# A change to a kernel

A Trainium2 kernel in raw Bass. Each change is traced through the code before it is run; then its result is given, and at the end why.

## The inputs

From the reference program:

~~~python
kernel_name = 'mk_gps_d1_gnn_r16_8e442d'
~~~

The reference program's inputs, by name, type and shape:

~~~text
x: float32 [3125, 256]
src: int32 [50000]
dst: int32 [50000]
edge_type_3: int32 [50000]
L0_gnn_conv_w: float32 [3, 3, 256, 256]
L0_gnn_gru_wih: float32 [3, 768, 256]
L0_gnn_gru_whh: float32 [3, 768, 256]
L0_gnn_gru_bih: float32 [3, 768]
L0_gnn_gru_bhh: float32 [3, 768]
L0_gnn_ln_gamma: float32 [256]
L0_gnn_ln_beta: float32 [256]
L0_mix_Wqkv: float32 [768, 256]
L0_mix_bqkv: float32 [768]
L0_mix_Wproj: float32 [256, 256]
L0_mix_bproj: float32 [256]
L0_mix_temperature: float32 [1, 8, 1, 1]
L0_ffn_Wg: float32 [256, 8]
L0_ffn_bg: float32 [8]
L0_ffn_W1: float32 [8, 256, 1024]
L0_ffn_b1: float32 [8, 1024]
L0_ffn_W2: float32 [8, 1024, 256]
L0_ffn_b2: float32 [8, 256]
~~~

## The kernel

This version passes the check below. Parts that the changes do not touch are left out, as marked.

~~~python
import concourse.bass as bass
from concourse import mybir
from contextlib import ExitStack
import math
F32 = mybir.dt.float32
F16 = mybir.dt.float16
BF16 = mybir.dt.bfloat16
I16 = mybir.dt.int16
I32 = mybir.dt.int32
ALU = mybir.AluOpType
ACT = mybir.ActivationFunctionType
AX = mybir.AxisListType
N, C, E = 3125, 256, 50000
STEPS, TYPES = 3, 3
P = 128
KC = C // P
PT = 112
TILES = 28
NP = PT * TILES
# ... lines 20 to 26 stand in the diff
EROWS = E // P
EREST = E - EROWS * P
EB = 4
NCH = EB * P
BATCH = 2
NB = (EROWS + BATCH) // BATCH
MB = NB - 1
FIRST = NCH - NB * BATCH
SLABS = 12
NU = TYPES * KC
# ... lines 37 to 43 stand in the diff
ND = HD // 2 + 1
QUAD = P // HD
PLACES = ND + 1
PIECES = ((0, 5), (5, 9), (9, 13), (13, ND))
VD = HD + 1
SC = float(HD) ** 0.25
XPT, HID = 8, 1024
HC = HID // P
ST = 2 * P
SLOTS = (2 * NP // ST + XPT) * ST
HALF = TILES // 2
TPAD, XPAD = 16, 4
SPARE = NP
def diagonal(j):
    return j % PLACES if j % PLACES == ND else ND - 1 - j % PLACES
def counted(eng, sem, base):
    count = [0]
    def step(ins):
        count[0] += 1
        ins.then_inc(sem, 1)
        eng.wait_ge(sem, base + count[0])
        return count[0]
    return step
def scoped(nc, ctx):
    mine = []
    def sem(name):
        mine.append(nc.alloc_semaphore(name))
        return mine[-1]
    def give_back():
# ... lines 73 to 76 left out
def gps_layer_kernel(nc, A):
    def sb(name, shape, dt=F32):
        return nc.alloc_sbuf_tensor(name, shape, dt)
    sem = nc.alloc_semaphore
    out = A["out"]
    table0 = nc.dram_tensor("xn_rows", [NP, 2 * C], F16).ap()
    tables = [table0] + [nc.dram_tensor(f"h_rows{s}", [TYPES * NP, 2 * C], F16).ap() for s in (1, 2)]
# ... lines 84 to 89 left out
    keys = sb("keys", [P, NB * BATCH])
# ... lines 91 to 95 left out
    shift = sb("shift", [P, 1])
    iota_keys = sb("iota_keys", [P, NKEY], F16)
# ... lines 98 to 100 left out
    iota_d = sb("iota_d", [P, DT], I32)
    with nc.Block() as block:
        @block.gpsimd
        def _(e):
# ... lines 105 to 109 left out
            e.iota(iota_d[:, :], [[1, DT]], base=0, channel_multiplier=0).then_inc(s_c, 1)
        @block.vector
        def _(e):
            e.wait_ge(s_c, 3)
            for t in range(TYPES):
                e.tensor_scalar(iota_keys[:, t * DT:(t + 1) * DT], iota_d[:, :], TYPEKEY * t, None, ALU.add).then_inc(cdve, 1)
            e.wait_ge(cdve, 3)
    edges = {"keys": keys, "bases": bases, "main_at": main_at, "shift": shift, "idx0": idx0, "idx1": idx1, "tab": tab}
    landed = [nc.alloc_semaphore(f"g_landed{r}") for r in range(SLABS)]
    with nc.sbuf_tensor("xnT", [P, KC, NP], F32) as xnT:
        ring = xnT[:, :, :].rearrange("p k n -> p (k n)").bitcast(F16)[:, 0:SLABS * BATCH * 2 * C].rearrange("p (r b c) -> p r b c", r=SLABS, b=BATCH)
        with nc.sbuf_tensor("acc_mix", [PT, TILES, C], F32) as acc:
            mix(nc, A, acc, xnT, ident, ones, acc_rows, edges, table0, hT0, ring, landed)
        gnn(nc, A, tables, [hT0] + hTs, idx0, idx1, keys, bases, main_at, shift, tab, iota_keys, ident, acc_rows, xf, ring, landed)
    ffn(nc, A, acc_rows, ident, ones, xf, out)
def mix(nc, A, acc, xnT, ident, ones, acc_rows, edges, rows_to, cols_to, ring, landed):
    q_cols = nc.dram_tensor("q_cols", [KC, P + P // 2, NP], F32).ap()
    with ExitStack() as ctx:
        def sb(name, shape, dt=F32):
            return ctx.enter_context(nc.sbuf_tensor(f"mix_{name}", shape, dt))
# ... lines 130 to 134 left out
        mix_answers(nc, A, acc, q_cols, K, acc_rows, edges["idx0"], rows_to, ring, landed)
def turned_queries(q_cols, u, a, b):
    q = q_cols[u % KC]
    return bass.AP(q.tensor, q.offset + 4 * a * NP + u // KC * GW, [[NP, P], [4 * NP, b - a], [1, GW]])
# ... lines 139 to 141 left out
def mix_moments(nc, A, acc, xnT, ident, ones, q_cols, K, edges, rows_to, cols_to):
    with ExitStack() as ctx:
        sem = scoped(nc, ctx)
        def sb(name, shape, dt=F32):
            return ctx.enter_context(nc.sbuf_tensor(f"mk_{name}", shape, dt))
        def ps(name, shape):
            return ctx.enter_context(nc.psum_tensor(f"mk_{name}", shape, F32))
# ... lines 149 to 185 left out
        gm = [room[0:PT, i * 4 * C:(i + 1) * 4 * C].bitcast(F16).rearrange("p (t c) -> p t c", t=4) for i in range(2)]
# ... lines 187 to 194 left out
        low3 = line[:, 3 * NB:3 * NB + NB * BATCH]
        late, most = (line[:, 1200 + 16 * i:1200 + 16 * i + n] for i, n in ((0, NG), (1, 5)))
        most_i = line[:, 1232:1233].bitcast(I32)
        pm = [ps(f"pm{i}", [P, 512]) for i in range(5)]
        ptt = ps("ptt", [P, 2, KC, PT])
        pkv = [ps(f"pkv{b}", [P, 2 * C]) for b in range(2)]
        S = {n: sem(f"mk_{n}") for n in ("in", "w_in", "bq2", "zero", "mask", "wq", "set", "biased", "bq_in", "bq_sum", "bq", "q_sum", "q_out", "q_norm", "q_root", "q_dve", "q_spread", "q_new",
                                         "kv", "sq", "v", "ss", "root", "small", "ext", "wrap", "linear", "feat", "mm", "sums", "turned", "factor", "out")}
# ... lines 203 to 209 left out
        keys, bases, main_at, shift, idx0, idx1, tab = (edges[n] for n in ("keys", "bases", "main_at", "shift", "idx0", "idx1", "tab"))
        pt = [pm[i][:, :].rearrange("p (b q) -> p b q", b=EB) for i in range(3)]
        pl = [pkv[i][0:1, :] for i in range(2)]
        pb, pf = pm[3][:, 0:NB * BATCH], pm[4][:, 8:9]
# ... lines 214 to 222 left out
            e.dma_start(ei[0:n, k, 3, :], a[3 * P * P:EROWS * P].rearrange("(r q) -> r q", q=P)).then_inc(e_in, 16)
            e.dma_start(ei[n:n + 1, k, 3, 0:EREST], a[EROWS * P:E].rearrange("(r q) -> r q", r=1)).then_inc(e_in, 16)
        def dve_edges(e):
            step = counted(e, e_d, 0)
            e.wait_ge(e_in, 16 * 15)
            step(e.tensor_copy(ef[:, :, :, :], ei[:, :, :, :]))
            step(e.tensor_scalar(inside[:, :, :], ef[:, 1, :, :], float(N), None, ALU.is_lt))
            step(e.scalar_tensor_tensor(out=target[:, :, :], in0=ef[:, 1, :, :], scalar=1.0, in1=inside[:, :, :], op0=ALU.add, op1=ALU.mult))
            step(e.tensor_scalar(target[:, :, :], target[:, :, :], -1.0, -1.0, ALU.add, ALU.max))
            e.tensor_copy(rows[:, 0, :, :], ef[:, 0, :, :]).then_inc(e_row, 1)
            e.scalar_tensor_tensor(out=rows[:, 1, :, :], in0=ef[:, 2, :, :], scalar=float(NP), in1=ef[:, 0, :, :], op0=ALU.mult, op1=ALU.add).then_inc(e_row, 1)
            step(e.scalar_tensor_tensor(out=ef[:, 2, :, :], in0=ef[:, 2, :, :], scalar=TYPEKEY, in1=target[:, :, :], op0=ALU.mult, op1=ALU.add))
            step(e.tensor_scalar(inside[:, :, :], target[:, :, :], 0.0, None, ALU.is_ge))
            step(e.scalar_tensor_tensor(out=ef[:, 2, :, :], in0=ef[:, 2, :, :], scalar=1.0, in1=inside[:, :, :], op0=ALU.add, op1=ALU.mult))
            e.tensor_scalar(rows[:, 2, :, :], ef[:, 2, :, :], -1.0, None, ALU.add).then_inc(e_row, 1)
            e.tensor_reduce(lim[:, 1, :], target[:, :, :], AX.X, ALU.max).then_inc(e_lim, 1)
            step(e.tensor_scalar(ef[:, 1, :, :], inside[:, :, :], -float(2 * NODST), float(2 * NODST), ALU.mult, ALU.add))
            step(e.tensor_tensor(target[:, :, :], target[:, :, :], ef[:, 1, :, :], ALU.add))
            e.tensor_reduce(lim[:, 0, :], target[:, :, :], AX.X, ALU.min).then_inc(e_lim, 1)
            e.wait_ge(e_t, 2)
            e.tensor_copy(idx0[:, :], pt[0][:, :, :].rearrange("p a b -> p (a b)")).then_inc(e_row, 1)
            e.tensor_copy(idx1[:, :], pt[1][:, :, :].rearrange("p a b -> p (a b)")).then_inc(e_row, 1)
            e.wait_ge(e_pl, 2)
            step(e.tensor_reduce(low[:, :], pl[0][:, FIRST:NCH].rearrange("a (b c) -> a b c", c=BATCH), AX.X, ALU.min))
            step(e.tensor_reduce(high[:, :], pl[1][:, FIRST:NCH].rearrange("a (b c) -> a b c", c=BATCH), AX.X, ALU.max))
            step(e.tensor_scalar(low[:, :], low[:, :], float(NP), None, ALU.min))
            e.tensor_copy(low3[:, :].rearrange("a (b c) -> a b c", c=BATCH), low[:, :].unsqueeze(2).to_broadcast([1, NB, BATCH])).then_inc(e_low, 1)
            step(e.tensor_copy(bases[:, :], low[:, :]))
            step(e.tensor_tensor(span[:, :], high[:, :], low[:, :], ALU.subtract))
# ... lines 252 to 260 stand in the diff
                step(e.tensor_scalar(late[:, g:g + 1], late[:, g:g + 1], float(node_at(g)), None, ALU.is_ge))
            step(e.tensor_scalar(late[:, NG - 1:NG], most[:, 0:1], float(DT), None, ALU.is_ge))
            step(e.tensor_reduce(most[:, 2:3], late[:, :], AX.X, ALU.max))
            step(e.tensor_scalar(most[:, 4:5], most[:, 2:3], NULL, None, ALU.mult))
            e.sem_inc(e_flag, 1)
            step(e.tensor_scalar(most[:, 1:2], most[:, 1:2], 1.0, None, ALU.add))
            step(e.tensor_scalar(most[:, 3:4], most[:, 2:3], float(NB - 1), 1.0, ALU.mult, ALU.add))
            step(e.tensor_copy(tab[:, 0:1], most[:, 1:2]))
            step(e.tensor_copy(tab[:, 1:2], most[:, 3:4]))
            step(e.tensor_scalar(low[:, :], low[:, :], most[:, 4:5], float(NP), ALU.add, ALU.min))
            step(e.tensor_copy(main_at[:, :], low[:, :]))
            e.wait_ge(e_pf, 1)
            step(e.tensor_copy(shift[:, :], pf[:, :]))
            e.wait_ge(e_t, 3)
            e.wait_ge(e_pb, 1)
            step(e.tensor_copy(keys[:, :], pt[2][:, :, :].rearrange("p a b -> p (a b)")[:, FIRST:NCH]))
            step(e.tensor_tensor(keys[:, :], keys[:, :], pb[:, :], ALU.subtract))
        def pe_edges(e):
            e.wait_ge(e_row, 3)
            e.wait_ge(e_io, 2)
            for k in range(3):
                for b in range(EB):
                    last = e.matmul(pt[k][:, EB - 1 - b, :], rows[:, k, b, :], anti[:, :], start=True, stop=True)
                last.then_inc(e_t, 1)
            e.wait_ge(e_lim, 2)
            for k in range(2):
                for b in range(EB):
                    last = e.matmul(pl[k][:, (EB - 1 - b) * P:(EB - b) * P], lim[:, k, b:b + 1], anti[:, :], start=True, stop=True)
                last.then_inc(e_pl, 1)
# ... lines 290 to 341 left out
        with nc.Block() as block:
# ... lines 343 to 565 left out
            def _(e):
# ... lines 567 to 593 left out
                def factors():
                    step(e.tensor_tensor(factor[:, :, 0:QUAD], temp[:, :].rearrange("p (m h) -> p m h", h=QUAD), same_head[:, :].unsqueeze(1).to_broadcast([P, KC, QUAD]), ALU.mult))
                    step(e.tensor_reduce(own[:, :], factor[:, :, 0:QUAD], AX.X, ALU.add))
                    step(e.tensor_tensor(tsq[:, :], own[:, :], own[:, :], ALU.mult))
                    step(e.tensor_scalar(factor[:, :, 0:ND], tsq[:, :].unsqueeze(2).to_broadcast([P, KC, ND]), 1.0 / 16, None, ALU.mult))
# ... lines 599 to 603 left out
                    for r in (0, 64):
                        step(e.tensor_copy(unit[r:r + VD, :], ident[r:r + VD, r:r + VD]))
                        step(e.tensor_copy(spread_e[r:r + VD, :, :].rearrange("p (a q) e -> p a q e", q=2)[:, :, r // 64, :], ident[r:r + VD, r + 1:r + VD].unsqueeze(1).to_broadcast([VD, 2, HD])))
                    step(e.tensor_copy(K["window"][:, 0:P // 2], ident[:, P // 2:P]))
                    step(e.tensor_copy(K["window"][:, P // 2:P + P // 2], ident[:, :]))
                def inverse_norm(g):
# ... lines 610 to 613 left out
                    q(e.tensor_copy(qx[:, :, :, :], qr[:, :, :].rearrange("p t (m h) -> p (t m) h", h=QUAD).unsqueeze(2).to_broadcast([PT, 4 * KC, HD, QUAD])))
# ... lines 615 to 633 left out
                def extend(i):
# ... lines 635 to 639 left out
                    e.tensor_tensor(ext[i % 2][0:n, :, 0:HD], pkv[i % 2][0:n, 0:C].rearrange("p (h d) -> p h d", h=HEADS),
                                    ss[i % 2][0:n, 2, :].unsqueeze(2).to_broadcast([n, HEADS, HD]), ALU.mult).then_inc(S["ext"], 1)
                def features(i, h):
# ... lines 643 to 646 left out
                    turned = bass.AP(x[0:n, :, :].tensor, x[0:n, h:h + 1, :].offset, [list(a[0]), [E, 2], [1, ND], [1, HD]])
# ... lines 648 to 651 left out
                    ins = e.tensor_tensor(F[i % 2][0:n, h:h + 2, 0:ND * HD].rearrange("p h (d j) -> p h d j", d=ND),
                                          x[0:n, h:h + 2, 0:HD].unsqueeze(2).to_broadcast([n, 2, ND, HD]), turned, ALU.mult)
# ... lines 654 to 701 left out
                for m in range(3):
                    a, b = 15 * m, min(15 * m + 15, KC * PLACES)
                    e.wait_ge(S["turned"], m + 1)
                    e.tensor_tensor(M[:, a:b, :], pm[m][:, 0:(b - a) * VD].rearrange("p (j e) -> p j e", e=VD), f[:, a:b].unsqueeze(2).to_broadcast([P, b - a, VD]), ALU.mult).then_inc(S["factor"], 1)
                e.wait_ge(S["factor"], 3)
                e.tensor_tensor(W[:, 0:PLACES, :, :], M[:, 0:PLACES, 1:VD].unsqueeze(2).to_broadcast([P, PLACES, QUAD, HD]),
                                same_head[:, :].unsqueeze(1).unsqueeze(3).to_broadcast([P, PLACES, QUAD, HD]), ALU.mult)
# ... lines 709 to 714 left out
def mix_answers(nc, A, acc, q_cols, K, acc_rows, idx0, rows_from, ring, landed):
    with ExitStack() as ctx:
        sem = scoped(nc, ctx)
        def sb(name, shape, dt=F32):
            return ctx.enter_context(nc.sbuf_tensor(f"ma_{name}", shape, dt))
        def ps(name, shape):
            return ctx.enter_context(nc.psum_tensor(f"ma_{name}", shape, F32))
# ... lines 722 to 724 left out
        R = [K["R0"]] + [sb(f"R{i}", [P, ND, GW]) for i in range(1, RING)]
# ... lines 726 to 732 left out
        py = [ps(f"py{b}", [P, GW]) for b in range(2)]
        pz, pden = ps("pz", [P, GW]), ps("pden", [P, GW])
        po = [ps(f"po{b}", [PT, 2, C]) for b in range(2)]
        S = {n: sem(f"ma_{n}") for n in ("in", "T", "same", "small", "feat", "square", "z", "G", "den", "den_out", "inv", "y", "final", "po", "added", "parked")}
        r_in = [[sem(f"ma_r_in{i}{p}") for p in range(len(PIECES))] for i in range(RING)]
        with nc.Block() as block:
            @block.sync
            def _(e):
                def park(g):
                    e.wait_ge(S["added"], 2 * g + 2)
# ... lines 743 to 759 left out
            def _(e):
                for b in range(SLABS):
                    for c in range(BATCH):
                        o = FIRST + (b + 1) * BATCH + c
                        e.indirect_dma_start(ring[:, b, c, :], None, rows_from, bass.IndirectOffsetOnAxis(ap=idx0[:, o:o + 1], axis=0)).then_inc(landed[b], 16)
                for b in range(SLABS):
                    e.wait_ge(landed[b], 16 * BATCH)
            @block.tensor
            def _(e):
                def project(g):
                    e.wait_ge(S["in"], 16)
                    e.wait_ge(S["final"], KC * (g + 1))
                    for b in range(2):
                        if g:
                            e.wait_ge(S["added"], 2 * (g - 1) + b + 1)
# ... lines 775 to 830 left out
            def _(e):
                step = counted(e, S["small"], 0)
                e.tensor_copy(all_same[:, :, :], K["same_head"][:, :].unsqueeze(2).to_broadcast([P, QUAD, HD])).then_inc(S["same"], 1)
                def table(m):
                    x = K["window"][:, :]
                    near = bass.AP(x.tensor, x.offset, [list(x.ap[0]), [1, P], [4, ND]])
                    step(e.tensor_tensor(pairs[:, :, :], near, M[:, m * PLACES:m * PLACES + ND, 0].unsqueeze(1).to_broadcast([P, P, ND]), ALU.mult))
# ... lines 838 to 842 left out
                def add(g):
                    for b in range(2):
                        e.wait_ge(S["po"], 2 * g + b + 1)
                        r = acc[:, 4 * g + 2 * b:4 * g + 2 * b + 2, :]
                        e.tensor_tensor(r, r, po[b][:, :, :], ALU.add).then_inc(S["added"], 1)
# ... lines 848 to 878 left out
def halves(n):
    if n < TYPES * NG * (STEPS - 1):
        return SIZES[n // TYPES % NG] // (2 * PT)
    return SIZES[n - TYPES * NG * (STEPS - 1)] // (2 * PT)
def halves_before(n):
    return sum(halves(i) for i in range(n))
def least_batches(g):
    x = (NP - node_at(g)) / N
    return MB if g == NG - 1 else min(MB, math.ceil(MB * (1 - math.sqrt(1 - x))) + SURE + (KEPT if g else 0))
def gate_plan():
    def landed(b):
        return LANDS * (b + 1) + ARRIVES
    plan, done, t = [], 0, LEAD
    for p in range(GPU * UNITS + 1):
        g, at = p // (GPU * NU), p % (GPU * NU)
        if g < NG and at == 0:
            while done < least_batches(g):
                t = max(t, landed(done)) + COUNTS
                done += 1
        elif done < MB:
            behind = least_batches(min(g + 1, NG - 1)) - done >= GPU * NU - at
            if landed(done) + (0 if behind else SLACK) <= t:
                t += COUNTS
                done += 1
        plan.append(done)
        t += GATES * SIZES[min(g, NG - 1)] / GW
    return plan
NG = len(SIZES)
UNITS = NG * NU
PLAN = gate_plan()
def batches_before(p):
    return PLAN[p] if p >= 0 else 0
def batches_needed(g):
    return MB if g == NG - 1 else PLAN[GPU * NU * g] - (KEPT if g else 0)
def gnn(nc, A, tables, cols, idx0, idx1, keys, bases, main_at, shift, tab, iota_keys, ident, acc_rows, xf, ring, landed):
    with ExitStack() as ctx:
        sem = scoped(nc, ctx)
        def sb(name, shape, dt=F32):
            return ctx.enter_context(nc.sbuf_tensor(f"g_{name}", shape, dt))
        def ps(name, shape):
            return ctx.enter_context(nc.psum_tensor(f"g_{name}", shape, F32))
        wc = sb("wc", [P, TYPES, KC, 3 * C])
# ... lines 921 to 927 stand in the diff
        pre_at = sb("pre_at", [1, NB], I32)
        pre_now = sb("pre_now", [1, 1], I32)
        pre_idx = sb("pre_idx", [P, BATCH], I32)
        hT = [sb(f"hT{i}", [P, TYPES, KC, GW]) for i in range(2)]
        hn = sb("hn", [P, TYPES, KC, GW])
        rT, zT, t1, nT, dT = (sb(name, [P, GW]) for name in ("rT", "zT", "t1", "nT", "dT"))
        rows16 = [sb(f"rows16{i}", [PT, 4, 2 * C], F16) for i in range(2)]
        base = sb("base", [P, KC, GW])
        levels = sb("levels", [PT, 4, C])
        parked = rows16[0][:, :, :].bitcast(F32)
        scales = rows16[1][:, :, :].bitcast(F32)
        stat = sb("stat", [PT, 2, 6])
# ... lines 940 to 946 stand in the diff
                                        "dz", "hnew", "turn", "rows_hi", "rows_lo", "hsum", "zero", "scales", "moments", "spread", "levelled", "outer", "final", "rank", "product", "weights")}
        h_in = [sem(f"g_h_in{i}") for i in range(2)]
        w_type = [sem(f"g_w_type{t}") for t in range(TYPES)]
        row_store = [sem(f"g_row_store{i}") for i in range(2)]
        base_in = [sem(f"g_base_in{i}") for i in range(2)]
        parked_in = [sem(f"g_parked_in{i}") for i in range(2)]
        out_store = [sem(f"g_out_store{i}") for i in range(2)]
        col_store = [sem(f"g_col_store{t}") for t in range(TYPES)]
        V = [{n: sem(f"g{s}_pre_{n}") for n in ("idx", "paced", "onehot", "batch", "added", "now", "seen", "set", "done")} for s in range(STEPS)]
        pre_landed = [nc.alloc_semaphore(f"g{s}_pre_landed") for s in range(STEPS)]
        ROWS = TYPES * NG // 2
        ROW_HALVES = halves_before(TYPES * NG * (STEPS - 1))
        ENDS = [(g, b, NU * (g + 1) + 3 * b) for g in range(NG) for b in range(halves(TYPES * NG * (STEPS - 1) + g))]
        def last(s):
            return s == STEPS - 1
        def width(g):
            return SIZES[g]
        def place(q):
            return q // UNITS, q // NU % NG, q % NU // KC, q % KC
        def landings(s, b):
            return 16 * BATCH * (s * ((MB - 1 - b % SLABS) // SLABS + 1) + b // SLABS + 1)
        def turn_after(s, v):
            if last(s):
                return next(((g, 0, b) for o, (g, b, u) in enumerate(ENDS) if u == v), None)
            u = v - 2
            if u < 0:
                return None
            g, t, b = u // NU, u % NU // KC, u % KC
            return (g, t, b) if b < halves(turn_number(s, g, t)) else None
        def base_of(g):
            return (base, hn[:, 0, :, :])[g % 2]
        def turn_number(s, g, t):
            return TYPES * NG * (STEPS - 1) + g if last(s) else TYPES * (s * NG + g) + t
# ... lines 980 to 983 left out
        def count_batch(e, pg, rows, hot, start_sem):
            for c in range(BATCH):
                for part in range(2):
                    for k in range(KC):
                        o = part * C + k * P
                        mm = e.matmul(pg[:, k * TYPES:(k + 1) * TYPES, :].rearrange("p t d -> p (t d)"), rows[:, c, o:o + P], hot[:, c, :],
                                      start=(c == 0 and part == 0 and k == 0), stop=(c == BATCH - 1 and part == 1 and k == KC - 1), skip_group_check=True)
            mm.then_inc(start_sem, 1)
        def pe_pre(e, s):
            rounds, number = pre_rounds(e)
            with e.Fori(0, rounds) as r:
                with e.Fori(0, number) as b:
                    e.wait_ge(V[s]["onehot"], r * NB + b + 1)
                    e.wait_ge(pre_landed[s], r * (16 * BATCH * NB) + b * (16 * BATCH) + 16 * BATCH)
                    count_batch(e, pagg[0], pre_ring, onehot[:, 0, :, :], V[s]["batch"])
        def raw(t):
            flat = (hn, hT[1], hn)[t][:, :, :, :].rearrange("p t k n -> p (t k n)")
            return (flat[:, 0:KC * 3 * C].rearrange("p (k n) -> p k n", k=KC),
                    flat[:, KC * 3 * C:KC * 4 * C].rearrange("p (k n) -> p k n", k=KC))
        def pe_products(e, s, t):
            wi, wm = raw(t)
            e.wait_ge(w_type[t], 32 * (s + 1))
            for j, (bank, free) in enumerate(((pr, "r"), (ph, "t1"), (pi, "t2"), (pz, "z"))):
                m, half = j // 2, j % 2
                if t:
                    e.wait_ge(S["weights"], 4 * (TYPES * s + t - 1) + j + 1)
                elif s:
                    e.wait_ge(S[free], s * UNITS)
                for k in range(KC):
                    mm = e.matmul(bank[:, 0:384], wm[:, k, m * P:(m + 1) * P], wi[:, k, half * 384:(half + 1) * 384], start=(k == 0), stop=(k == KC - 1))
                mm.then_inc(S["product"], 1)
        def act_products(e, s):
            for t in range(TYPES):
                for j, bank in enumerate((pr, ph, pi, pz)):
                    e.wait_ge(S["product"], 4 * (TYPES * s + t) + j + 1)
                    e.activation(wc[:, t, j // 2, j % 2 * 384:(j % 2 + 1) * 384], bank[:, 0:384], ACT.Copy).then_inc(S["weights"], 1)
        def pe_lead(e, s):
            pe_products(e, s, 0)
            pe_pre(e, s)
            third = PLAN[0] // 3
            pe_products(e, s, 1)
            pe_range(e, s, 0, third)
            pe_products(e, s, 2)
            pe_range(e, s, third, PLAN[0])
        def pe_batches(e, s, p):
            pe_range(e, s, batches_before(p - 1) if p else PLAN[0], batches_before(p))
# ... lines 1030 to 1039 stand in the diff
            G, W = s * NG + g, width(g)
            for i, (p, gate, part, first, final, done, free) in enumerate((
                    (pr, 0, 0, True, False, "pr", "r"), (pr, 0, 1, False, True, "pr", "r"), (ph, 2, 0, True, True, "ph", "t1"),
                    (pi, 2, 1, True, True, "pi", "t2"), (pz, 1, 0, True, False, "pz", "z"), (pz, 1, 1, False, True, "pz", "z"))):
                pe_batches(e, s, GPU * v + i)
                if v % NU == 0 and i == 0:
                    e.wait_ge(h_in[G % 2], 16 * TYPES * (G // 2 + 1))
                    if v == 0:
                        e.wait_ge(S["weights"], 4 * TYPES * (s + 1))
                        e.wait_ge(S["w_in"], 16 * TYPES)
                if v % NU == 0 and i == 1:
                    e.wait_ge(S["added"], s * MB + batches_needed(g))
                if first and q:
                    e.wait_ge(S[free], q)
                for k in range(KC):
                    w = (wh, wc)[part][:, t, k, gate * C + m * P:gate * C + m * P + P]
                    x = hT[G % 2][:, t, k, 0:W] if part == 0 else agg[:, k * TYPES + t, node_at(g):node_at(g) + W]
                    mm = e.matmul(p[:, 0:W], w, x, start=(first and k == 0), stop=(final and k == KC - 1), skip_group_check=True)
                if final:
                    mm.then_inc(S[done], 1)
        def pe_turn(e, s, v):
            if turn_after(s, v) is None:
                return
            g, t, b = turn_after(s, v)
            n = turn_number(s, g, t)
            src = base_of(g) if last(s) else hn[:, t, :, :]
            if last(s):
                e.wait_ge(S["hsum"], (g + 1) * NU)
            else:
                e.wait_ge(S["hnew"], s * UNITS + g * NU + KC * (t + 1))
# ... lines 1070 to 1082 left out
        def act_clear(e, s, g):
            if s:
                e.wait_ge(S["added"], s * MB)
                e.wait_ge(V[s - 1]["done"], 1)
                e.wait_ge(S["pz"], (s - 1) * UNITS + (g + 1) * NU)
            a, n = node_at(g), width(g) + (DT if g == 0 else 0)
            e.activation(agg[:, :, a:a + n], zero[:, 0:1].unsqueeze(2).to_broadcast([P, KC * TYPES, n]), ACT.Copy).then_inc(S["cleared"], 1)
# ... lines 1090 to 1100 left out
            e.activation(nT[:, 0:W], t1[:, 0:W], ACT.Tanh, bias=bi[:, t, 4 + m:5 + m]).then_inc(S["n"], 1)
            e.wait_ge(S["pz"], q + 1)
            if q:
                e.wait_ge(S["dz"], q)
            e.activation(zT[:, 0:W], pz[:, 0:W], ACT.Sigmoid, bias=brz[:, t, 2 + m:3 + m]).then_inc(S["z"], 1)
        def act_turn(e, s, v):
            if last(s) or turn_after(s, v) is None:
                return
            g, t, b = turn_after(s, v)
            n = turn_number(s, g, t)
            if n >= 2 and b == 0:
                e.wait_ge(row_store[n % 2], 16 * (n // 2))
            rows = rows16[n % 2]
            e.wait_ge(S["turn"], halves_before(n) + b + 1)
            e.activation(rows[:, 2 * b:2 * b + 2, 0:C], ptr[:, :, :], ACT.Copy).then_inc(S["rows_hi"], 1)
        def dve_pre(e, s):
            rounds, number = pre_rounds(e)
            step = counted(e, V[s]["set"], 0)
            step(e.memset(pre_shift[:, :], 0.0))
            step(e.tensor_copy(pre_at[:, :], bases[:, :]))
            idx = idx1 if s else idx0
            with e.Fori(0, rounds) as r:
                with e.Fori(0, number) as b:
                    e.tensor_copy(pre_idx[:, :], idx[:, bass.ds(b * BATCH + FIRST, BATCH)]).then_inc(V[s]["idx"], 1)
                    e.scalar_tensor_tensor(out=onehot[:, 0, :, :], in0=iota_keys[:, :].unsqueeze(1).to_broadcast([P, BATCH, NKEY]), scalar=pre_shift[:, 0:1],
                                           in1=keys[:, bass.ds(b * BATCH, BATCH)].unsqueeze(2).to_broadcast([P, BATCH, NKEY]), op0=ALU.add, op1=ALU.is_equal).then_inc(V[s]["onehot"], 1)
                    e.tensor_copy(pre_now[:, :], pre_at[0:1, bass.ds(b, 1)]).then_inc(V[s]["now"], 1)
                    e.wait_ge(V[s]["now"], r * NB + b + 1)
                    e.sem_inc(V[s]["seen"], 1)
# ... lines 1130 to 1136 stand in the diff
                step(e.tensor_scalar(pre_at[:, :], pre_at[:, :], DT, NP, ALU.add, ALU.min))
            e.sem_inc(V[s]["done"], 1)
        def dve_add(e, s, b):
            o = e.value_load(main_at[0:1, b + 1:b + 2], min_val=0, max_val=NP)
# ... lines 1141 to 1161 stand in the diff
            g, t, b = turn_after(s, v)
            n = turn_number(s, g, t)
            rows = rows16[n % 2]
            e.wait_ge(S["rows_hi"], halves_before(n) + b + 1)
            e.tensor_tensor(rows[:, 2 * b:2 * b + 2, C:2 * C], ptr[:, :, :], rows[:, 2 * b:2 * b + 2, 0:C], ALU.subtract).then_inc(S["rows_lo"], 1)
        def visit(v):
            return ([(o, 1) for o, (g, b, u) in enumerate(ENDS) if u + 4 == v] + [(o, 0) for o, (g, b, u) in enumerate(ENDS) if u + 1 == v])
        def spreads_before(v):
            return sum(len(visit(u)) for u in range(v))
        def moments_at(o, k):
            u = ENDS[o][2] + (4 if k else 1)
            return spreads_before(u) + visit(u).index((o, k)) + 1
        def act_spreads(e, v):
            for o, k in visit(v):
                e.wait_ge(S["moments"], moments_at(o, k))
                e.activation(spread[k][:, :], inverse[k][:, :], ACT.Sqrt).then_inc(S["spread"], 1)
        def dve_moments(e, v, step):
            for o, k in visit(v):
                g, b, _ = ENDS[o]
                z = levels[:, 2 * (o % 2):2 * (o % 2) + 2, :]
                if k == 0:
                    e.wait_ge(S["turn"], ROW_HALVES + o + 1)
                else:
                    e.wait_ge(S["outer"], o + 1)
                for c in range(2):
                    step(e.bn_stats(stat[:, c, :], ptr[:, c, :] if k == 0 else z[:, c, :]))
                for c in range(2):
                    step(e.bn_aggr(mean[k][:, c, :], stat[:, c, :]))
                e.tensor_scalar(inverse[k][:, :], mean[k][:, :, 1], 1e-5, None, ALU.add).then_inc(S["moments"], 1)
# ... lines 1191 to 1231 left out
        def dve_difference(e, s, v):
            q = s * UNITS + v
            _, g, t, m = place(q)
            G, W = s * NG + g, width(g)
            if v % NU == 0:
# ... lines 1237 to 1245 left out
        def dve_new(e, s, v):
            q = s * UNITS + v
            _, g, t, m = place(q)
            G, W = s * NG + g, width(g)
            e.wait_ge(S["dz"], q + 1)
            if m == 0 and 0 < G <= (STEPS - 1) * NG:
# ... lines 1252 to 1257 left out
            if last(s):
                e.wait_ge(S["hnew"], q + 1)
                if v % NU == 0:
# ... lines 1261 to 1265 left out
        with nc.Block() as block:
            @block.gpsimd
            def _(e):
                rounds, number = pre_rounds(e)
                for s in range(STEPS):
# ... lines 1271 to 1273 left out
                    with e.Fori(0, rounds) as r:
                        with e.Fori(0, number) as b:
                            e.wait_ge(V[s]["idx"], r * NB + b + 1)
                            e.sem_inc(V[s]["paced"], 1)
                            for c in range(BATCH):
                                e.indirect_dma_start(pre_ring[:, c, :], None, tables[s], bass.IndirectOffsetOnAxis(ap=pre_idx[:, c:c + 1], axis=0)).then_inc(pre_landed[s], 16)
                    idx = idx1 if s else idx0
                    for b in range(0 if s else SLABS, MB):
                        if s * MB + b >= SLABS:
                            e.wait_ge(S["batch"], s * MB + b - SLABS + 1)
                        for c in range(BATCH):
                            o = FIRST + (b + 1) * BATCH + c
                            e.indirect_dma_start(ring[:, b % SLABS, c, :], None, tables[s], bass.IndirectOffsetOnAxis(ap=idx[:, o:o + 1], axis=0)).then_inc(landed[b % SLABS], 16)
            @block.sync
            def _(e):
                def load_states(G):
                    s, g = G // NG, G % NG
                    if G >= 2:
                        e.wait_ge(S["pz"], (G - 1) * NU)
                        e.wait_ge(S["d"], (G - 1) * NU)
                    if g == 1:
                        e.wait_ge(S["product"], 4 * TYPES * s + 8)
                    for t in range(TYPES):
                        src = cols[s][t] if s else cols[0]
                        if s:
                            e.wait_ge(col_store[t], 16 * ((s - 1) * NG + g + 1))
                        e.dma_start(hT[G % 2][:, t, :, 0:width(g)], src[:, :, node_at(g):node_at(g) + width(g)]).then_inc(h_in[G % 2], 16)
                def load_weight(s, t):
                    wi, wm = raw(t)
                    if s and t == 0:
                        for i in range(TYPES):
                            e.wait_ge(col_store[i], 16 * NG * s)
                        e.wait_ge(S["turn"], halves_before(TYPES * NG * s))
# ... lines 1307 to 1323 left out
                for G in range((STEPS - 1) * NG):
                    s, g = G // NG, G % NG
                    a, W = node_at(g), width(g)
                    load_states(G + 1)
                    for t in range(TYPES):
                        n = TYPES * G + t
                        e.wait_ge(S["hnew"], G * NU + KC * (t + 1))
# ... lines 1331 to 1333 left out
                    if g == NG - 1:
# ... lines 1335 to 1337 left out
                for v in range(UNITS + 6):
                    g = v // NU
# ... lines 1340 to 1346 left out
                    if v % NU == 0 and g < NG - 1:
                        load_states(s * NG + g + 1)
                    if v % NU == 4 and g < NG - 1:
# ... lines 1350 to 1374 left out
            def _(e):
                e.wait_ge(S["zero"], 1)
                for g in range(0, NG, 2):
                    act_clear(e, 0, g)
                for s in range(STEPS):
# ... lines 1380 to 1382 left out
                    for v in range(UNITS):
# ... lines 1384 to 1387 left out
                        if not last(s) and UNITS - NU <= v < UNITS - 1:
                            act_clear(e, s + 1, v - (UNITS - NU))
# ... lines 1390 to 1393 left out
                    if not last(s):
                        for g in range(NU - 1, NG):
                            act_clear(e, s + 1, g)
            @block.vector
            def _(e):
                e.memset(zero[:, :], 0.0).then_inc(S["zero"], 1)
                for g in range(1, NG, 2):
                    a, n = node_at(g), width(g)
                    e.memset(agg[:, :, a:a + n], 0.0).then_inc(S["cleared"], 1)
                step = counted(e, S["rank"], 0)
                for s in range(STEPS):
# ... lines 1405 to 1409 left out
                    for v in range(UNITS + (6 if last(s) else 2)):
                        if v < UNITS:
                            dve_batches(e, s, GPU * v + 1)
                            dve_batches(e, s, GPU * v + 2)
                        if 0 < v <= UNITS:
                            dve_difference(e, s, v - 1)
                        if v < UNITS:
                            dve_batches(e, s, GPU * v + 3)
# ... lines 1418 to 1423 left out
                        if v < UNITS:
                            dve_batches(e, s, GPU * v + 4)
                        if 0 < v <= UNITS:
                            dve_new(e, s, v - 1)
                        if v < UNITS:
                            dve_reset_gate(e, s, v)
                            dve_batches(e, s, GPU * v + 5)
                            dve_batches(e, s, GPU * v + 6)
# ... lines 1432 to 1435 left out
def ffn(nc, A, acc_rows, ident, ones, xf, out):
    with ExitStack() as ctx:
        sem = scoped(nc, ctx)
        def sb(name, shape, dt=F32):
            return ctx.enter_context(nc.sbuf_tensor(f"f_{name}", shape, dt))
# ... lines 1441 to 1446 left out
        before, column = sb("before", [PT, PT]), sb("column", [PT, 1])
# ... lines 1448 to 1474 left out
        bank = [ctx.enter_context(nc.psum_tensor(f"f_bank{i}", [P, 512], F32)) for i in range(8)]
# ... lines 1476 to 1482 left out
        S = {n: sem(f"f_{n}") for n in ("dve", "turned", "copied", "logits", "set", "made", "gate_in", "zeroed",
                                        "gap", "exp", "taken", "counts", "offsets", "ranks", "placed", "lane", "found", "idx", "bias",
                                        "now", "xturned", "xcopied", "hidden_sum", "hidden", "expert_sum", "result", "plain", "past", "added", "stored", "paced")}
# ... lines 1486 to 1504 left out
        def dve_choose(e, step):
# ... lines 1506 to 1508 left out
            iob = io[:, 0:XPT].unsqueeze(1).to_broadcast([PT, TILES, XPT])
            e.wait_ge(S["gate_in"], 32)
            e.wait_ge(S["logits"], TILES)
            step(e.tensor_tensor(lg[:, :, :], pl, bg[:, :].unsqueeze(1).to_broadcast([PT, TILES, XPT]), ALU.add))
            for k in range(2):
                step(e.tensor_reduce(top[:, k, :], lg[:, :, :], AX.X, ALU.max))
                step(e.tensor_tensor(at_top[:, :, :], lg[:, :, :], top[:, k, :].unsqueeze(2).to_broadcast([PT, TILES, XPT]), ALU.is_equal))
# ... lines 1516 to 1518 left out
                if k == 0:
                    step(e.tensor_tensor(mine[0][:, :, :], iob, chosen[:, 0, :].unsqueeze(2).to_broadcast([PT, TILES, XPT]), ALU.is_equal))
# ... lines 1521 to 1524 left out
            for k, c in enumerate((low, high)):
                step(e.tensor_tensor(mine[k][:, :, :], iob, c[:, :].unsqueeze(2).to_broadcast([PT, TILES, XPT]), ALU.is_equal))
# ... lines 1527 to 1538 left out
        def dve_place(e, step):
# ... lines 1540 to 1549 left out
            step(e.tensor_scalar(full_i[:, :], full_i[:, :], ST.bit_length() - 1, None, ALU.logical_shift_right))
# ... lines 1551 to 1558 left out
            e.tensor_tensor(offset[:, :, :], upto[:, TPAD - 1:TPAD + TILES - 1, :], spare[:, XPAD:].unsqueeze(1).to_broadcast([1, TILES, XPT]), ALU.add).then_inc(S["offsets"], 1)
# ... lines 1560 to 1568 left out
            step(e.tensor_scalar(part_i[:, 1, :, :], pos[:, :, :], P.bit_length() - 1, None, ALU.logical_shift_right))
            step(e.tensor_copy(part[:, :, :, :], part_i[:, :, :, :]))
        def dve_lanes(e):
            BLOCKS = SLOTS // P
            for j in range(4):
# ... lines 1574 to 1577 left out
                e.tensor_tensor(block_of[:, :, :], io[:, 0:BLOCKS].unsqueeze(1).to_broadcast([PT, HALF, BLOCKS]),
                                part[:, 1, k, i:i + HALF].unsqueeze(2).to_broadcast([PT, HALF, BLOCKS]), ALU.is_equal).then_inc(S["lane"], 1)
                e.tensor_tensor(lane[j % 2], io[:, :].unsqueeze(1).to_broadcast([PT, HALF, P]),
                                part[:, 0, k, i:i + HALF].unsqueeze(2).to_broadcast([PT, HALF, P]), ALU.is_equal).then_inc(S["lane"], 1)
                e.wait_ge(S["lane"], 4 * j + 2)
                e.tensor_tensor(b[:, :, 0:BLOCKS], block_of[:, :, :], row_less[:, k, i:i + HALF].unsqueeze(2).to_broadcast([PT, HALF, BLOCKS]), ALU.mult).then_inc(S["lane"], 1)
                e.tensor_tensor(b[:, :, BLOCKS:], block_of[:, :, :], weight[:, k, i:i + HALF].unsqueeze(2).to_broadcast([PT, HALF, BLOCKS]), ALU.mult).then_inc(S["lane"], 1)
                e.wait_ge(S["lane"], 4 * j + 4)
        with nc.Block() as block:
            @block.sync
            def _(e):
# ... lines 1589 to 1609 left out
                e.wait_ge(S["added"], total * 2 + 2)
# ... lines 1611 to 1613 left out
            def _(e):
# ... lines 1615 to 1626 left out
                def fetch(n):
                    for c in range(2):
                        e.indirect_dma_start(xg[:, c, :], None, xf, bass.IndirectOffsetOnAxis(ap=n[:, c:c + 1], axis=0)).then_inc(fetched, 16)
# ... lines 1630 to 1633 left out
                with e.Fori(0, total) as t:
                    e.wait_ge(S["xturned"], t + 3)
                    e.tensor_copy(now[:, :], src[:, bass.ds(t * 2 + 4, 2)]).then_inc(S["now"], 1)
# ... lines 1637 to 1639 left out
                    e.tensor_copy(past[:, :], idx[:, bass.ds(t * 2, 2)]).then_inc(S["past"], 1)
                    e.wait_ge(S["past"], t + 1)
                    for c in range(2):
                        e.wait_ge(S["result"], t * 2 + c + 1 + 2)
                        e.sem_inc(S["paced"], 1)
                        e.indirect_dma_start(acc_rows, bass.IndirectOffsetOnAxis(ap=past[:, c:c + 1], axis=0), ys[:, c, :], None, compute_op=ALU.add).then_inc(x_st[c], 16)
                        e.wait_ge(x_st[c], t * 16 + 16)
                        e.sem_inc(S["added"], 1)
            @block.tensor
            def _(e):
# ... lines 1650 to 1678 left out
                for x in range(XPT):
                    e.wait_ge(x_in[x % 2], 32 * (x // 2 + 1))
                    with expert_tiles(e, x) as t:
                        e.wait_ge(S["xcopied"], t + 1)
                        for m in range(HC):
                            e.wait_ge(S["hidden"], t * HC + m + 1)
                            for k in range(KC):
                                mm = e.matmul(p1[m % 4], w1[:, x % 2, k, m * P:(m + 1) * P], slotsT[:, k, bass.ds(t * ST, ST)], start=(k == 0), stop=(k == KC - 1))
# ... lines 1687 to 1696 left out
            def _(e):
# ... lines 1698 to 1708 left out
                for x in range(XPT):
                    with expert_tiles(e, x) as t:
# ... lines 1711 to 1716 left out
                        e.activation(slotsT[:, :, bass.ds(t * ST + ST, ST)], px, ACT.Copy).then_inc(S["xcopied"], 1)
            @block.vector
            def _(e):
# ... lines 1720 to 1727 left out
                step(e.tensor_tensor(row_less[:, :, :], ids[:, :].unsqueeze(1).to_broadcast([PT, 2, TILES]), part[:, 0, :, :], ALU.subtract))
# ... lines 1729 to 1736 left out
                e.sem_inc(S["added"], 2)
                for x in range(XPT):
                    with expert_tiles(e, x) as t:
                        for c in range(2):
                            e.wait_ge(S["expert_sum"], t * 2 + c + 1 + 2)
                            e.wait_ge(S["added"], t * 2 + c + 1)
                            e.tensor_tensor(ys[:, c, :], p2[c], b2[:, x, :], ALU.add).then_inc(S["plain"], 1)
                            e.wait_ge(S["plain"], t * 2 + c + 1)
                            e.tensor_tensor(ys[:, c, :], ys[:, c, :], slot_weight[:, bass.ds(t * 2 + c, 1)].to_broadcast([P, C]), ALU.mult).then_inc(S["result"], 1)
# ... lines 1746 to 1772 left out
~~~

## The check

Each version is built for the chip and then run in the instruction-level simulator with its race detector on. The run must end, and the outputs must be finite and agree with the reference within bounds. A version can fail by a data race, a semaphore race, a deadlock, NaN or inf, wrong values, a read of memory that it has not written, or a refusal by the build. The simulator fills memory that was never written with NaN and refuses most reads of bytes that still belong to an earlier tile.

## Change 1, to the kernel above

~~~diff
--- before.py
+++ after.py
@@ -20,7 +20,7 @@
 GW = 4 * PT
 GROUPS = NP // GW
 LAST = N - PT * (TILES - 1)
-DT = 48
+DT = 42
 NKEY = TYPES * DT
 TYPEKEY = 0.25
 NODST = 4000
@@ -37,7 +37,9 @@
 SIZES = (2 * PT,) + (GW,) * (GROUPS - 1) + (2 * PT,)
 GPU = 6
 LEAD, LANDS, ARRIVES, COUNTS, GATES, SLACK = 17.0, 2.5, 2.5, 0.56, 1.56, 8.0
-BANKS, KEPT, SURE = 3, 3, 1
+BANKS, HALVES, KEPT, SURE = 3, 2, 3, 1
+SUMS = BANKS * HALVES
+AHEAD, HOTS = 3, 6
 NULL = 8192.0
 MOST = (N - 1) // DT + 1
 HEADS, HD = 8, 32
@@ -252,9 +254,9 @@
             step(e.tensor_reduce(most[:, 0:1], span[:, :], AX.X, ALU.max))
             step(e.tensor_scalar(most[:, 0:1], most[:, 0:1], 0.0, None, ALU.max))
             step(e.tensor_copy(most_i[:, :], most[:, 0:1]))
-            step(e.tensor_scalar(most_i[:, :], most_i[:, :], 4, None, ALU.logical_shift_right))
-            step(e.tensor_scalar(most_i[:, :], most_i[:, :], 171, None, ALU.mult))
-            step(e.tensor_scalar(most_i[:, :], most_i[:, :], 9, None, ALU.logical_shift_right))
+            step(e.tensor_scalar(most_i[:, :], most_i[:, :], 1, None, ALU.logical_shift_right))
+            step(e.tensor_scalar(most_i[:, :], most_i[:, :], 3121, None, ALU.mult))
+            step(e.tensor_scalar(most_i[:, :], most_i[:, :], 16, None, ALU.logical_shift_right))
             step(e.tensor_copy(most[:, 1:2], most_i[:, :]))
             for g in range(NG - 1):
                 step(e.tensor_reduce(late[:, g:g + 1], high[:, batches_needed(g) + 1:NB], AX.X, ALU.max))
@@ -921,7 +923,7 @@
         wh = sb("wh", [P, TYPES, KC, 3 * C])
         bi, bh, brz = (sb(name, [P, TYPES, 6]) for name in ("bi", "bh", "brz"))
         pre_ring = sb("pre_ring", [P, BATCH, 2 * C], F16)
-        onehot = sb("onehot", [P, 4, BATCH, NKEY], F16)
+        onehot = sb("onehot", [P, HOTS, BATCH, NKEY], F16)
         agg = sb("agg", [P, KC * TYPES, NP + DT])
         zero = sb("zero", [P, 1])
         pre_shift = sb("pre_shift", [P, 1])
@@ -940,7 +942,8 @@
         mean = [sb(f"mean{i}", [PT, 2, 2]) for i in range(2)]
         inverse = [sb(f"inverse{i}", [PT, 2]) for i in range(2)]
         spread = [sb(f"spread{i}", [PT, 2]) for i in range(2)]
-        pagg = [ps(f"pagg{i}", [P, KC * TYPES, DT]) for i in range(BANKS)]
+        pbank = [ps(f"pagg{i}", [P, HALVES, KC * TYPES, DT]) for i in range(BANKS)]
+        pagg = [pbank[i % BANKS][:, i // BANKS, :, :] for i in range(SUMS)]
         pr, pz, pi, ph = (ps(n, [P, GW]) for n in ("pr", "pz", "pi", "ph"))
         ptr = ps("ptr", [PT, 2, C])
         S = {n: sem(f"g_{n}") for n in ("w_in", "b_in", "set", "onehot", "batch", "added", "cleared", "pr", "pz", "pi", "ph", "r", "z", "t1", "t2", "n", "d",
@@ -1030,10 +1033,10 @@
         def pe_range(e, s, first, end):
             for b in range(first, end):
                 e.wait_ge(S["onehot"], s * MB + b + 1)
-                if b >= BANKS:
-                    e.wait_ge(S["added"], s * MB + b - BANKS + 1)
+                if b >= SUMS:
+                    e.wait_ge(S["added"], s * MB + b - SUMS + 1)
                 e.wait_ge(landed[b % SLABS], landings(s, b))
-                count_batch(e, pagg[b % BANKS], ring[:, b % SLABS, :, :], onehot[:, b % 4, :, :], S["batch"])
+                count_batch(e, pagg[b % SUMS], ring[:, b % SLABS, :, :], onehot[:, b % HOTS, :, :], S["batch"])
         def pe_unit(e, s, v):
             q = s * UNITS + v
             _, g, t, m = place(q)
@@ -1130,7 +1133,7 @@
                     o = e.value_load(pre_now[0:1, 0:1], min_val=0, max_val=NP)
                     e.wait_ge(S["cleared"], NG * (s + 1))
                     e.wait_ge(V[s]["batch"], r * NB + b + 1)
-                    e.tensor_tensor(agg[:, :, bass.ds(o, DT)], agg[:, :, bass.ds(o, DT)], pagg[0][:, :, :], ALU.add).then_inc(V[s]["added"], 1)
+                    e.tensor_tensor(agg[:, :, bass.ds(o, DT)], agg[:, :, bass.ds(o, DT)], pagg[0], ALU.add).then_inc(V[s]["added"], 1)
                     e.wait_ge(V[s]["added"], r * NB + b + 1)
                 step = counted(e, V[s]["set"], r * 2 + 2)
                 step(e.tensor_scalar(pre_shift[:, :], pre_shift[:, :], float(DT), None, ALU.add))
@@ -1141,21 +1144,22 @@
             e.wait_ge(S["batch"], s * MB + b + 1)
             if b:
                 e.wait_ge(S["added"], s * MB + b)
-            e.tensor_tensor(agg[:, :, bass.ds(o, DT)], agg[:, :, bass.ds(o, DT)], pagg[b % BANKS][:, :, :], ALU.add).then_inc(S["added"], 1)
+            e.tensor_tensor(agg[:, :, bass.ds(o, DT)], agg[:, :, bass.ds(o, DT)], pagg[b % SUMS], ALU.add).then_inc(S["added"], 1)
         def dve_onehot(e, s, b):
-            e.scalar_tensor_tensor(out=onehot[:, b % 4, :, :], in0=iota_keys[:, :].unsqueeze(1).to_broadcast([P, BATCH, NKEY]), scalar=shift[:, 0:1],
+            e.scalar_tensor_tensor(out=onehot[:, b % HOTS, :, :], in0=iota_keys[:, :].unsqueeze(1).to_broadcast([P, BATCH, NKEY]), scalar=shift[:, 0:1],
                                    in1=keys[:, BATCH * (b + 1):BATCH * (b + 2)].unsqueeze(2).to_broadcast([P, BATCH, NKEY]), op0=ALU.add, op1=ALU.is_equal).then_inc(S["onehot"], 1)
         def dve_batches(e, s, p):
             for b in range(batches_before(p - 1), batches_before(p)):
-                if b >= BANKS and not PLAN[0] <= b < PLAN[0] + BANKS:
-                    dve_add(e, s, b - BANKS)
+                if b >= KEPT and not PLAN[0] <= b < PLAN[0] + KEPT:
+                    dve_add(e, s, b - KEPT)
                 if b == 0:
-                    dve_onehot(e, s, 0)
-                if b + 1 < MB:
-                    dve_onehot(e, s, b + 1)
+                    for i in range(AHEAD):
+                        dve_onehot(e, s, i)
+                if b + AHEAD < MB:
+                    dve_onehot(e, s, b + AHEAD)
                 if b in (PLAN[0] - 1, MB - 1):
-                    for i in range(BANKS):
-                        dve_add(e, s, b - BANKS + 1 + i)
+                    for i in range(KEPT):
+                        dve_add(e, s, b - KEPT + 1 + i)
         def dve_lo(e, s, v):
             if last(s) or turn_after(s, v) is None:
                 return
~~~

### Trace

1. Hunks in order.
 - `DT = 42` was 48. It touches `NKEY` (126 from 144), `iota_d`, `iota_keys`, `agg`, the PSUM sums and the window logic.
 - New constants are `HALVES = 2`, `SUMS = 6`, `AHEAD = 3`, `HOTS = 6`. `KEPT` and `BANKS` stay 3.
 - The integer division of `most_i` becomes a shift by 1, a multiply by 3121 and a shift by 16.
 - `onehot` goes from 4 to 6 slots.
 - `pagg` becomes six views over three PSUM tensors `pbank`.
 - `pe_range` waits for `added` six batches back and uses slots mod `SUMS` and `HOTS`.
 - `dve_pre` and `dve_add` read `pagg[...]` as a view.
 - `dve_onehot` uses mod `HOTS`. `dve_batches` runs one-hots three ahead and adds three behind.

2. Does the new division give floor(x/42)? After the shift n = x >> 1, and floor(x/42) = floor(n/21). 3121 * 21 = 65541, which is 5 above 65536. The excess reaches the next integer only when n * 5 >= 65536, so n must be about 13107; n here is at most about 1562. The product, 1562 * 3121 = 4,875,002, is below 2^24, so the fp32 arithmetic named by the Trainium skill's VectorE page keeps it exact. x = 41 gives 20 * 3121 >> 16 = 0; x = 42 gives 65541 >> 16 = 1. The division is right.

3. Do the fp16 keys stay exact? `iota_keys` holds 0..41 plus 0, 0.25 or 0.5, all exact in fp16. The `late` test, the `pre_at` step and `pre_shift` all use `DT`. `agg` has NP + 42 columns and an offset o is at most NP, so `bass.ds(o, DT)` ends inside. `act_clear` for g == 0 clears n = width + 42 columns, from the same `DT`. Closed.

4. SBUF: `onehot` goes from 4*2*144*2 = 2304 B to 6*2*126*2 = 3024 B, up 720 B. `agg` loses 6*6*4 = 144 B, and `iota_keys` shrinks by 36 B. Growth is about 540 B; the total cannot be formed from the printed lines.

5. PSUM shape: `pbank` is [P, 2, 6, 42] fp32, 504 * 4 = 2016 B, within one 2048 B bank. Three of these, four of `pr, pz, pi, ph` and `ptr` make eight banks. Half 0 covers bytes 0..1007 and half 1 covers 1008..2015. A matmul output is 3*42 = 126 columns, contiguous in its half, so the `rearrange` is legal. The VectorE add has one PSUM input and one SBUF input, which is allowed.

6. Accumulation bits: does `start` of one half damage the other? Batch 0 writes bank 0 half 0 and batch 3 writes bank 0 half 1. `count_batch` issues one group wholly before the next, and matmuls complete in program order. The start of batch 3 clears bits over the bank, not data, and no later matmul adds to batch 0. Inside a group the first k = 1 matmul meets clear bits and overwrites. Values survive.

7. One-hot slots: at b = 0 VectorE writes 0, 1, 2 and then 3; b = 1 writes 4; b = 2 writes 5; b = 3 does `dve_add(0)` and then writes 6 into slot 0. That add waits `S["batch"] >= s*MB + 1`, so the PE has finished reading slot 0. In the middle, one-hot b+3 goes over slot (b-3)%6 after add b-3. For b from PLAN[0] to PLAN[0]+2 the add is skipped, but the flush at PLAN[0]-1 did those adds already. At the end `b + AHEAD < MB` stops the writes. No overwrite.

8. Counts and progress: the PE at batch 6 waits `added >= s*MB + 1`, and add 0 is issued in VectorE iteration 3 and needs only PE batch 0. At the flush, add b waits for PE batch b, whose one-hot was written three iterations earlier. `batches_needed(g) = PLAN - KEPT` equals the adds issued when iteration PLAN-1 has begun, namely through PLAN-4. No cycle is visible; lines left out are not judged.

9. Bank access between TensorE and VectorE: can PE batch b write its bank while VectorE adds batch b-3? Batches 0 and 3 share `pbank[0]`: `pagg[i] = pbank[i % BANKS][:, i // BANKS, ...]`, so `pagg[0]` and `pagg[3]` are two halves of one bank. Both use all 128 partitions. PE batch 3 waits `S["onehot"] >= s*MB + 4`, its landed slab, and no `added`, since 3 < `SUMS`. One-hot 3 is written in iteration 0 of VectorE, before `dve_add(0)`, which comes in iteration 3. `dve_add(0)` waits only for `S["batch"] >= s*MB + 1`, the end of batch 0. Nothing makes either side of the pair {PE writes for batch 3, VectorE read for batch 0} wait for the other.

10. Is a middle trip covered? PE batch 9 waits `added >= s*MB + 4`, which is add 3, and one-hot 9, issued in iteration 6 after add 3. Batch 6 uses bank 0 half 0 and is added in iteration 9. Batch 9, writing bank 0 half 1, needs only add 3 behind it, so it is again free against add 6. Before the change the wait `b - BANKS + 1` put add b-3 ahead of batch b, the only other user of that bank. The new wait orders same-half reuse only.

11. Do disjoint bytes excuse it? The Trainium skill's PSUM page says two engines on one bank × quadrant collide whether or not the bytes overlap, that the hardware does not arbitrate, and that guarding must go by bank × quadrant rather than address. TensorE write against VectorE read is a measured case. In the lead `pe_range` issues batches 2, 3, 4 back to back as rows land, while VectorE writes a few one-hots and then adds batch 0, so real overlap is likely too.

12. Other seams: `pe_pre` uses `pagg[0]` and finishes before `dve_pre` ends, and main batch 0 needs a one-hot written after it, so bank 0 is quiet there. At a step's end the flush adds all batches before the next step's one-hots.

13. Weighing: division, slots, counts, bits and bank size all hold. The fault left is the unordered TensorE write and VectorE read in one bank, first met at batches 3 and 0 of step 0. The forecast is a bank conflict reported as a data race; the remaining doubt is whether the checker judges by bank or only by bytes.

Verdict before the run: it fails with a data race (chance of passing: 30 in 100).

### Result

The version failed with a data race.

~~~text
PsumBankConflict: PSUM bank conflict (core 0): PE WRITE(g_pagg0) and the earlier DVE READ(g_pagg0) both use PSUM bank 0, partitions 0-31, and nothing orders them: the earlier instruction is DVE instruction #609 and engine PE is only synchronized with DVE instructions through #606.
Prior Instruction I-19935 : DVE TensorTensor out=[dt.float32@g_agg_set:R[DVE_tmp_19938][[19068, 128], [3178, 6], [1, 42]]] in=[dt.float32@g_agg_set:R[DVE_tmp_19938][[19068, 128], [3178, 6], [1, 42]], dt.float32@g_pagg0_set:[[504, 128], [1, 252]]] op=AluOpType.add  update:S[g_added]++1
Current Instruction I-8486 :  PE Matmult wait:S[g_landed3]>=32 out=[dt.float32@g_pagg0_set+252:[[504, 128], [1, 126]]] in=[dt.float16@g_onehot_set+756:[[1512, 128], [1, 126]], dt.float16@xnT_set+3072:[[12544, 128], [1, 128]]] start_tensor_calc=True stop_tensor_calc=False tile_size=(128, 128) tile_position=(0, 0) 
~~~

## Trying a fix

Step 9 found it: the PE write at `g_pagg0_set+252`, behind `g_landed3`, is batch 3; DVE #609 reads offset 0 for batch 0, beyond the ordered #606. The wait in `pe_range` must count add b-3, the bank's previous user; waiting there leaves both halves, slots and look-ahead intact.

~~~diff
--- before.py
+++ after.py
@@ -1034,6 +1034,6 @@
             for b in range(first, end):
                 e.wait_ge(S["onehot"], s * MB + b + 1)
-                if b >= SUMS:
-                    e.wait_ge(S["added"], s * MB + b - SUMS + 1)
+                if b >= BANKS:
+                    e.wait_ge(S["added"], s * MB + b - BANKS + 1)
                 e.wait_ge(landed[b % SLABS], landings(s, b))
                 count_batch(e, pagg[b % SUMS], ring[:, b % SLABS, :, :], onehot[:, b % HOTS, :, :], S["batch"])
~~~

Batch b now starts after add b-3, so the other half of its bank is never being read. The new risk is a deadlock, but add b-3 needs only batch b-3, and `KEPT` and `BANKS` are both 3, so adds keep their former places while one-hots come earlier. The flush already covers the skipped adds. A second fault in left-out lines remains possible, though the six slots and the division trace cleanly. Chance of passing: 88 in 100.

The patched version passed the check.

The patched version passed; it was not run on a chip. The patch cures the fault: in the lead and in later units PE waits for add b-3, the last reader of the bank. It gives up PE running up to six batches ahead of the adds, so the second halves bring no further overlap, while `DT` and the one-hot look-ahead stay. The forecast's "needs only batch b-3" is false: from its second add on, `dve_add` also waits for the preceding add.

## Why change 1 failed

The deciding rule is that two engines that access one PSUM bank × quadrant at the same time collide even at disjoint bytes; it stands in the Trainium skill's PSUM page. The passing kernel gave each live batch its own bank, and `b - BANKS + 1` made PE wait for that bank's last add. By that page overlap on a chip raises `PSUM_COLLISION` and corrupts reads, so a run on a chip can give wrong values (not run).

The trace in hindsight. The forecast before the run was right, and step 9 decided it. The result settles step 13's doubt: the checker judges by bank.

Step 10's "again free against add 6" is false. Clearing all of `agg` implies `node_at(0)` = 2912, from a left-out line, so `PLAN[0]` is 9 and `PLAN[1]` is 9. Batch 9 then follows the wait for `batches_needed(0)` = 9 adds, and add 6 comes in the flush of iteration 8, not "in iteration 9". Step 8's `batches_needed(g) = PLAN - KEPT` holds only for the middle groups: the code subtracts nothing for g = 0 and returns `MB` for the last group.

Step 11's "batches 2, 3, 4 back to back" fails likewise: `third` is 3, so `pe_products(e, s, 2)` stands between batches 2 and 3.

Step 4's "about 540 B" omits `iota_d`, which loses 24 B: about 516 B.

To carry over. When several accumulators are packed into one PSUM bank, check the waits between every two accesses from different engines among TensorE, VectorE and ScalarE, reads and writes alike, per bank × quadrant and in both directions, since a wait that protects reuse of the same half does not order the neighbouring half.
